# Second layer norm and output tail: more groups hidden in the expert loop, reordered closing groups, and a split final store

A Trainium2 kernel in raw Bass, reviewed for correctness before it was run.

## The reference

~~~python
import numpy as np
import jax
import jax.numpy as jnp
def _softmax(x, axis=-1):
    return jax.nn.softmax(x, axis=axis)
def _gelu(x):
    return jax.nn.gelu(x, approximate=True)
def _silu(x):
    return jax.nn.silu(x)
def _sigmoid(x):
    return jax.nn.sigmoid(x)
def _layernorm(x, axis=-1, eps=1e-05):
    m = jnp.mean(x, axis=axis, keepdims=True)
    v = jnp.var(x, axis=axis, keepdims=True)
    return (x - m) / jnp.sqrt(v + eps)
def _scatter_add(tgt, idx, src, axis=0):
    return tgt.at[idx].add(src)
def _segment_sum(src, seg, n):
    return jax.ops.segment_sum(src, seg, n)
kernel_name = 'mk_seq_postln_d1_jaxref_r4_feef26'
def setup_inputs(seed: int=0):
    np.random.seed(seed)
    _w = jnp.asarray
    def _L0_attn_setup():
        import jax, jax.numpy as jnp
        import numpy as np
        B, N, C = (8, 1024, 256)
        key = jax.random.key(seed)
        k1, k2, k3 = jax.random.split(key, 3)
        x = jax.random.normal(k1, (B, N, C), dtype=jnp.float32)
        w_qkv = jax.random.normal(k2, (3 * C, C), dtype=jnp.float32) * C ** (-0.5)
        w_conv1 = jax.random.normal(k3, (C,), dtype=jnp.float32) * C ** (-0.5)
        return {'x': x, 'w_qkv': w_qkv, 'w_conv1': w_conv1}
    _L0_attn_in = _L0_attn_setup()
    def _L0_ffn_setup():
        import jax, jax.numpy as jnp
        import numpy as np
        D = 256
        H = 192
        E = 8
        K = 2
        NS = 2
        ROUTE_SCALE = 1.0
        def _gated_mlp(x, w1, w2):
            h = x @ w1.T
            y, g = jnp.split(h, 2, axis=-1)
            return y * jax.nn.silu(g) @ w2.T
        key = jax.random.key(seed)
        ks = jax.random.split(key, 6)
        s = 0.02
        return {'x': jax.random.normal(ks[0], (2, 256, D), jnp.float32), 'gate_w': jax.random.normal(ks[1], (E, D), jnp.float32) * s, 'W1': jax.random.normal(ks[2], (E, 2 * H, D), jnp.float32) * s, 'W2': jax.random.normal(ks[3], (E, D, H), jnp.float32) * s, 'Ws1': jax.random.normal(ks[4], (2 * NS * H, D), jnp.float32) * s, 'Ws2': jax.random.normal(ks[5], (D, NS * H), jnp.float32) * s}
    _L0_ffn_in = _L0_ffn_setup()
    _d = {'L0_attn_x': _L0_attn_in['x'], 'L0_attn_w_qkv': _L0_attn_in['w_qkv'], 'L0_attn_w_conv1': _L0_attn_in['w_conv1'], 'L0_ffn_gate_w': _L0_ffn_in['gate_w'], 'L0_ffn_W1': _L0_ffn_in['W1'], 'L0_ffn_W2': _L0_ffn_in['W2'], 'L0_ffn_Ws1': _L0_ffn_in['Ws1'], 'L0_ffn_Ws2': _L0_ffn_in['Ws2']}
    _x0 = _d['L0_attn_x']
    _d['L0_attn_x'] = jax.random.normal(jax.random.fold_in(jax.random.key(seed), 1), (2, 2048, 256), dtype=_x0.dtype)
    del _x0
    return _d
def reference(L0_attn_x, L0_attn_w_qkv, L0_attn_w_conv1, L0_ffn_gate_w, L0_ffn_W1, L0_ffn_W2, L0_ffn_Ws1, L0_ffn_Ws2):
    def _L0_attn_ref(x, w_qkv, w_conv1):
        import jax, jax.numpy as jnp
        import numpy as np
        B, N, C = (8, 1024, 256)
        b, n, c = x.shape
        scale = c ** (-0.5)
        qkv = jnp.einsum('bnc,dc->bnd', x, w_qkv)
        q = qkv[..., :c]
        k = qkv[..., c:2 * c]
        v = qkv[..., 2 * c:]
        agent = jnp.einsum('bnc,c->bn', q, w_conv1)
        agent_attn = jax.nn.softmax(jnp.einsum('bn,bnc->bc', agent * scale, k), axis=-1)
        agent_v = jax.nn.softmax(jnp.einsum('bc,bnc->bn', agent_attn, v), axis=-1)
        agent_v = jnp.einsum('bn,bnc->bc', agent_v, v)
        agent_tok = jax.nn.softmax(agent[:, :, None], axis=-1)
        return agent_tok * agent_v[:, None, :]
    def _L0_ffn_ref(x, gate_w, W1, W2, Ws1, Ws2):
        import jax, jax.numpy as jnp
        import numpy as np
        D = 256
        H = 192
        E = 8
        K = 2
        NS = 2
        ROUTE_SCALE = 1.0
        def _gated_mlp(x, w1, w2):
            h = x @ w1.T
            y, g = jnp.split(h, 2, axis=-1)
            return y * jax.nn.silu(g) @ w2.T
        x_shape = x.shape
        xf = x.reshape(-1, D)
        T = xf.shape[0]
        scores = jax.nn.softmax((xf @ gate_w.T).astype(jnp.float32), axis=-1)
        top_vals, top_idx = jax.lax.top_k(scores, K)
        weights = (top_vals * ROUTE_SCALE).astype(x.dtype)
        w_dense = jnp.zeros((T, E), x.dtype).at[jnp.arange(T)[:, None], top_idx].set(weights)
        h = jnp.einsum('td,ehd->teh', xf, W1)
        y, g = jnp.split(h, 2, axis=-1)
        eo = jnp.einsum('teh,edh->ted', y * jax.nn.silu(g), W2)
        z = jnp.einsum('te,ted->td', w_dense, eo)
        z = z + _gated_mlp(xf, Ws1, Ws2)
        return z.reshape(x_shape)
    x = L0_attn_x
    x = _layernorm(x + _L0_attn_ref(x, L0_attn_w_qkv, L0_attn_w_conv1), axis=-1)
    x = _layernorm(x + _L0_ffn_ref(x, L0_ffn_gate_w, L0_ffn_W1, L0_ffn_W2, L0_ffn_Ws1, L0_ffn_Ws2), axis=-1)
    return x
_drawn_inputs = setup_inputs
def setup_inputs(seed=0):
    import zlib
    import numpy as np
    out = dict(_drawn_inputs(seed))
    spreads = {}
    factors = {'L0_ffn_gate_w': 8.0,
     'L0_ffn_W1': 8.0,
     'L0_ffn_W2': 8.0,
     'L0_ffn_Ws1': 2.875,
     'L0_ffn_Ws2': 2.794}
    for name, (base, spread) in spreads.items():
        noise = np.random.default_rng([zlib.crc32(name.encode()), seed]).standard_normal(out[name].shape)
        drawn = base * np.exp(spread * noise) if base else spread * noise
        out[name] = jnp.asarray(drawn.astype(out[name].dtype))
    for name, factor in factors.items():
        out[name] = (out[name] * factor).astype(out[name].dtype)
    return out
~~~

## The kernel before

This version passed the check below.

Parts that the change does not touch are left out, as marked.

~~~python
from contextlib import ExitStack
import numpy as np
import concourse.bass as bass
import concourse.mybir as mybir
F32 = mybir.dt.float32
F32R = mybir.dt.float32r
I32 = mybir.dt.int32
BF16 = mybir.dt.bfloat16
ALU = mybir.AluOpType
ACT = mybir.ActivationFunctionType
AX = mybir.AxisListType
RMAX = bass.bass_isa.ReduceOp.max
RADD = bass.bass_isa.ReduceOp.add
P = 128
B, N, C = 2, 2048, 256
TB = N // P
NT = B * TB
KC = C // P
E, K, H = 8, 2, 192
F = 2 * H
HS = 384
MC = HS // P
G = 4
GT = G * P
NG = NT // G
NP = NG // 2
EPS = 1e-5
SCALE = float(C) ** -0.5
CAP = B * N + P
BLOCKS = (K * B * N + E * (P - 1)) // P
NBK = -(-BLOCKS // 4) * 4
PAIRS = NBK // 2
IDLE = NBK - K * B * N // P
ROWS = E * CAP + IDLE * P
CX = C + 2 + E
DUMMY = K * B * N
OUTS = DUMMY + NBK * P
HR = H - P
RING = 1536
FULL = 24
FULL_AFTER = 4
CLOSED = 5
CLOSED_PAIRS = -(-((K * CLOSED * GT + E * (P - 1)) // P) // 2)
HIDDEN = 2
COMBINE = CLOSED_PAIRS + 7
assert FULL * P <= K * FULL_AFTER * GT - E * (P - 1) and FULL % 4 == 0
def post_norm_layer(nc, x, w_qkv, w_kv_t, w_conv, gate_t, w1_t, w2_t, ws1_t, ws2_t, out):
    rows_in = nc.dram_tensor("rows_in", [ROWS, CX], F32, kind="Internal").ap()
    rows_out = nc.dram_tensor("rows_out", [OUTS, C], F32, kind="Internal").ap()
    with ExitStack() as ctx:
        def sb(name, shape, dt=F32):
            return ctx.enter_context(nc.sbuf_tensor(name, shape, dt))
        def sem(name):
            return ctx.enter_context(nc.semaphore(name))
        def pair(name):
            return [sem(f"{name}_even"), sem(f"{name}_odd")]
        xs = sb("xs", [P, NT, C])
        w1hi, w1lo = (sb(f"w1{n}", [P, E, KC, F], F32R) for n in ("hi", "lo"))
        w2hi, w2lo = (sb(f"w2{n}", [P, E, C], F32R) for n in ("hi", "lo"))
        w2rhi, w2rlo = (sb(f"w2r{n}", [P, E, C], F32R) for n in ("hi", "lo"))
        ws1hi, ws1lo = (sb(f"ws1{n}", [P, KC, 2 * HS], F32R) for n in ("hi", "lo"))
        ws2hi, ws2lo = (sb(f"ws2{n}", [P, MC, C], F32R) for n in ("hi", "lo"))
        x2 = [sb(f"x2_{n}", [P, G, CX]) for n in range(2)]
        xthi, xtlo = (sb(f"xt{n}", [P, KC, GT], F32R) for n in ("hi", "lo"))
        hthi, htlo = (sb(f"ht{n}", [P, MC, GT], F32R) for n in ("hi", "lo"))
        mix = sb("mix", [P, 4, GT])
        stage = sb("stage", [P, 2, 3072])
        ones = sb("ones", [P, P])
        ident = sb("ident", [P, P])
        gatef = sb("gatef", [P, KC, E])
        gate = sb("gate", [P, KC, 2, E], F32R)
        wcol = sb("wcol", [P, KC])
        epst = sb("epst", [P, 1])
        tok = sb("tok", [P, B, TB])
        tok2 = sb("tok2", [P, B, TB])
        lv = sb("lv", [P, B, TB])
        att = sb("att", [P, C])
        small = sb("small", [P, B, 8])
        bst = sb("bst", [P, G, 6])
        mv = sb("mv", [P, NT, 2])
        rstd = sb("rstd", [P, NT])
        minus = sb("minus", [P, NT])
        row0 = sb("row0", [P, C])
        junk = sb("junk", [P, 2, C])
        sums1 = sb("sums1", [P, C])
        rowsum = sb("rowsum", [P, NT])
        nmean = sb("nmean", [P, NT])
        square = sb("square", [P, NT])
        vareps = sb("vareps", [P, NT])
        rough = sb("rough", [P, NT])
        half = sb("half", [P, G])
        rn = sb("rn", [P, 2, G])
        slot = sb("slot", [P, NT, K], I32)
        token = sb("token", [P, NT])
        row = sb("row", [P, 4])
        spare = sb("spare", [P, NBK])
# ... lines 97 to 111 left out
        trib = sb("trib", [P, P], BF16)
        ln2t = sb("ln2t", [P, 5, NT])
        ebase = sb("ebase", [P, E])
        jota = sb("jota", [P, NBK])
# ... lines 116 to 133 left out
        bank = ctx.enter_context(nc.psum_tensor("bank", [P, 8, 512], F32))
# ... lines 135 to 154 left out
        ring = [work[:, n * RING:(n + 1) * RING] for n in range(3)]
        padded = work[:, 3 * RING:3 * RING + B * TB * 32].rearrange("p (b t m) -> p b t m", b=B, m=32)
        wvt = work[:, 3 * RING + B * TB * 32:4 * RING].rearrange("p (k c) -> p k c", k=KC)
        agent = padded[:, :, :, 0]
        by = [work[:, at_y + n * 2 * C:at_y + (n + 1) * 2 * C] for n in range(4)]
# ... lines 160 to 163 left out
        bhlo = [htlof[:, n * 2 * P:(n + 1) * 2 * P].rearrange("p (b t) -> p b t", b=2) for n in range(2)]
        ln2 = [ln2t[:, n] for n in range(5)]
        tokf = tok[:].rearrange("p b t -> p (b t)")
        bank_x, bank_h = banks[0:2], [bank[:, 2 + 2 * n:4 + 2 * n] for n in range(2)]
        bank_t, bank_y = banks[6], banks[7]
        s_x = [sem(f"x_loaded{n}") for n in range(NG)]
        s_wq, s_wk, s_wv, s_wvt, s_gate = (sem(f"{n}_loaded") for n in ("wq", "wk", "wv", "wv_t", "gate"))
        s_raw = [sem(f"raw_loaded{n}") for n in range(10)]
# ... lines 172 to 174 left out
        s_a, s_apsum = sem("conv_spread"), sem("agent_row")
        s_dve, s_pe, s_act = ([sem(f"att{b}_{n}") for b in range(B)] for n in ("vector", "tensor", "scalar"))
        s_dot = sem("token_dots")
        s_tsh, s_tex, s_trc, s_tok = (sem(f"token_{n}") for n in ("shift", "exp", "reciprocal", "softmax"))
        s_add, s_nm, s_sq = sem("att_added"), sem("ln1_mean"), sem("ln1_squares")
        s_row0, s_row1 = sem("value_row0"), sem("value_row1")
        s_x2, s_xtp, s_xhi, s_xt = sem("x2"), sem("x2t_psum"), sem("x2t_hi"), sem("x2t")
        s_rs, s_vareps = sem("ln1_rstd"), sem("ln1_var_eps")
        s_lg, s_m = sem("logits"), sem("chosen")
        s_pos, s_slot, s_sc = sem("positions"), sem("slots"), pair("scattered")
        s_lsum, s_top8, s_idx, s_sel, s_place, s_tmp = (
            sem(f"route_{n}") for n in ("logits", "top8", "index", "masks", "places", "terms"))
        s_newton = [sem(f"ln1_newton{n}") for n in range(4)]
        s_h, s_sg, s_pr = sem("hidden_psum"), sem("silu"), sem("product")
        s_hhi, s_ht = sem("hidden_hi"), sem("hidden")
        s_z = [sem(f"shared_psum{u}") for u in range(2)]
        s_zev = [sem(f"shared_added{u}") for u in range(2)]
        s_tb, s_tbl, s_pack = sem("table_steps"), sem("block_table"), sem("experts_packed")
        s_ends = sem("ends_of_regions")
        s_same, s_row, s_to = sem("second_choices"), sem("block_rows"), sem("block_places")
        s_ld = [sem(f"rows_loaded{n}") for n in range(4)]
        s_bxp, s_bxhi, s_bx = sem("rows_t_psum"), sem("rows_t_hi"), sem("rows_t")
        s_bh, s_bsg, s_bpr = sem("expert_hidden"), sem("expert_silu"), sem("expert_product")
        s_bhp, s_bhhi, s_bht = sem("expert_ht_psum"), sem("expert_ht_hi"), sem("expert_ht")
        s_by, s_byev = sem("expert_out"), sem("expert_row")
        s_st = [sem(f"rows_stored{n}") for n in range(4)]
        s_below, s_tanh, s_weight = sem("logits_below"), sem("tanh"), sem("row_weights")
        s_soft = [sem(f"row_{n}") for n in ("denominators", "reciprocals", "exps", "sums", "shares", "seconds")]
        s_got = [sem(f"results_added{q}") for q in range(NG)]
        s_bst, s_var, s_std = sem("ln2_sums"), sem("ln2_stats"), sem("ln2_std")
        s_vare, s_rough = sem("ln2_var_eps"), sem("ln2_rough")
        s_n = [sem(f"ln2_newton{n}") for n in range(5)]
        s_shift = sem("ln2_shift")
        s_fin, s_out, s_tick = sem("ln2_ready"), sem("out_stored"), sem("wait_taken")
        block = ctx.enter_context(nc.Block())
        DVE = ["g_row", "g", "max", "rcp", "col", "lmax", "mrow", "neg", "prcp", "s_row", "s"]
        PE = ["g", "g_spread", "logits", "col", "r", "lmax_t", "lmax_b", "psum", "s_spread", "value"]
        SCALAR = ["exp", "p"]
        def dve(name):
            return 1 + DVE.index(name)
        def pe_at(name):
            return 1 + PE.index(name)
        def act_at(name):
            return 1 + SCALAR.index(name)
        LN_AHEAD = 2
        EARLY = 10
        DOTS = ([("agent", 0, t) for t in range(TB)] + [("agent", 1, t) for t in range(EARLY)]
                + [("logit", 0, t) for t in range(TB)] + [("agent", 1, t) for t in range(EARLY, TB)]
                + [("logit", 1, t) for t in range(TB)])
        def dot_at(kind, b, t):
            return 1 + DOTS.index((kind, b, t))
        token_bank, max_bank, sum_bank = (banks[5], banks[3]), (banks[6], banks[3]), (banks[7], banks[3])
        def hidden(g, m):
            return MC * g + m
        def buf(g, m):
            return hidden(g, m) % 2
        def pairs(step):
            for j in range(PAIRS + 2):
                step(j, lambda d, j=j: j + d if 0 <= j + d < PAIRS else None)
        def parts(s1, s2, a, b, r):
            return ([s1[:].rearrange("p k f -> p (k f)"), s2[:].rearrange("p m c -> p (m c)")]
                    + [a[:, 2 * n:2 * n + 2].rearrange("p e k f -> p (e k f)") for n in range(4)]
                    + [w[:, 4 * n:4 * n + 4].rearrange("p e c -> p (e c)") for w in (b, r) for n in range(2)])
        HI = parts(ws1hi, ws2hi, w1hi, w2hi, w2rhi)
        LO = parts(ws1lo, ws2lo, w1lo, w2lo, w2rlo)
        PIECES = len(HI)
        DMAS = [1, 1, 2, 2, 2, 2, 1, 1, 2, 2]
        RAW = [ring[n % 3][:, 0:HI[n].shape[1]] for n in range(PIECES)]
        @block.sync
        def _(sp):
            def load_x(q):
                b, t = q * G // TB, q * G % TB
                sp.dma_start(xs[:, q * G:(q + 1) * G, :],
                             x[b].rearrange("(p j) c -> p j c", j=TB)[:, t:t + G, :]).then_inc(s_x[q], 16)
            def room_for(n):
                if n >= 3:
# ... lines 251 to 256 left out
            sp.dma_start(wv, w_qkv[2 * C:3 * C].rearrange("(k p) c -> p k c", p=P)).then_inc(s_wv, 16)
            for q in range(NP, NG):
                load_x(q)
            sp.dma_start(RAW[0].rearrange("p (k f) -> p k f", k=KC),
# ... lines 261 to 277 left out
                    sp.dma_start(RAW[8 + n][h * HR:(h + 1) * HR].rearrange("p (e c) -> p e c", e=4),
                                 w2_t[4 * n:4 * n + 4, P:H].rearrange("e p c -> p e c")).then_inc(s_raw[8 + n], 16)
            sp.wait_ge(s_mem, 2)
            for n in range(IDLE):
                sp.dma_start(rows_in[E * CAP + n * P:E * CAP + (n + 1) * P, :], clear[:]).then_inc(s_pad, 16)
            def load_rows(j):
                if j >= 4:
                    sp.wait_ge(s_bxp, j - 3)
                    sp.wait_ge(s_to, (j - 4) // 2 + 1)
                for b in (2 * j, 2 * j + 1):
                    r = sp.value_load(brow[0:1, b:b + 1], min_val=0, max_val=ROWS - P)
                    sp.dma_start(xq[j // 2 % 2][:, b % 4], rows_in[bass.ds(r, P), :]).then_inc(s_ld[j % 4], 16)
            sp.wait_ge(s_wlo, PIECES)
            for n in range(2):
                sp.wait_ge(s_sc[n], 16 * K * G * (FULL_AFTER // 2))
            sp.wait_ge(s_tbl, 1)
            for j in range(4):
                load_rows(j)
            sp.wait_ge(s_ends, 1)
            for e in range(E):
                r = sp.value_load(zrow[0:1, e:e + 1], min_val=0, max_val=ROWS - P)
                sp.dma_start(rows_in[bass.ds(r, P), :], clear[:]).then_inc(s_pad, 16)
            for j in range(4, FULL // 2):
                load_rows(j)
            for n in range(2):
                sp.wait_ge(s_sc[n], 16 * K * G * NP)
            sp.wait_ge(s_pad, 16 * (IDLE + E))
            sp.wait_ge(s_tbl, 2)
            for j in range(FULL // 2, PAIRS):
                load_rows(j)
            for q in range(NG):
                sp.wait_ge(s_fin, 2 * q + 2)
                sp.dma_start(out[q * G // TB].rearrange("(p j) c -> p j c", j=TB)[:, q * G % TB:q * G % TB + G, :],
                             xs[:, q * G:(q + 1) * G, :]).then_inc(s_out, 16)
            sp.wait_ge(s_out, 16 * NG)
        @block.gpsimd
        def _(pool):
            pool.memset(ones[:], 1.0).then_inc(s_mem, 1)
            pool.memset(ident[:], 0.0)
            pool.memset(epst[:], EPS)
            pool.memset(padded, 0.0).then_inc(s_zero, 1)
            pool.memset(chosen[:], 0.0)
            pool.memset(onesb[:], 1.0)
            pool.memset(half[:], -0.5)
            pool.memset(tri, 1.0)
            pool.memset(clear[:, 0:C], 0.0)
            pool.memset(clear[:, C:CX], float(OUTS)).then_inc(s_mem, 1)
            pool.wait_ge(s_mem, 2)
            pool.affine_select(out=ident[:], in_=ident[:], compare_op=ALU.not_equal, fill=1.0, base=0,
                               pattern=[[-1, P]], channel_multiplier=1)
            pool.affine_select(out=tri, in_=tri, compare_op=ALU.is_gt, fill=0.0, base=0,
                               pattern=[[1, P]], channel_multiplier=-1).then_inc(s_mem, 1)
            pool.wait_ge(s_mem, 3)
            pool.tensor_copy(trib[:], tri)
            pool.iota(begin[:], [[CAP, E]], base=0, channel_multiplier=0, allow_small_or_imprecise_dtypes=True)
            pool.iota(ebase[:], [[CAP, E]], base=0, channel_multiplier=0, allow_small_or_imprecise_dtypes=True)
            pool.iota(eota[:], [[1, E]], base=0, channel_multiplier=0, allow_small_or_imprecise_dtypes=True)
            pool.iota(jota[:], [[1, NBK]], base=0, channel_multiplier=0, allow_small_or_imprecise_dtypes=True)
            pool.iota(token[:], [[N, B], [1, TB]], base=0, channel_multiplier=TB,
                      allow_small_or_imprecise_dtypes=True)
            pool.iota(spare[:], [[P, NBK]], base=DUMMY, channel_multiplier=1, allow_small_or_imprecise_dtypes=True)
            pool.iota(thr[:], [[P, NT]], base=0, channel_multiplier=0,
                      allow_small_or_imprecise_dtypes=True).then_inc(s_set, 1)
            def low(n):
                pool.wait_ge(s_whi, n + 1)
                pool.tensor_tensor(LO[n], RAW[n], HI[n].bitcast(F32), ALU.subtract).then_inc(s_wlo, 1)
            def token_shift(b):
                pool.wait_ge(s_dot, dot_at("agent", b, TB - 1))
                pool.tensor_tensor(tok2[:, b, :], agent[:, b, :], agent[:, b, :], ALU.subtract).then_inc(s_tsh, 1)
            def token_softmax(b):
                pool.wait_ge(s_trc, b + 1)
                pool.tensor_tensor(tok[:, b, :], tok[:, b, :], tok2[:, b, :], ALU.mult).then_inc(s_tok, 1)
            def rough_rstd(g):
                tiles = slice(g * G, (g + 1) * G)
                pool.wait_ge(s_sq, (g + 1) * G)
                pool.tensor_scalar(vareps[:, tiles], square[:, tiles], 1.0 / C, EPS, ALU.mult, ALU.add).then_inc(s_vareps, 1)
                pool.wait_ge(s_vareps, g + 1)
                pool.tensor_tensor(rough[:, tiles], vareps[:, tiles], half[:], ALU.pow).then_inc(s_newton[0], 1)
            token_shift(0)
            token_softmax(0)
# ... lines 358 to 373 left out
            low(9)
            for q in range(NG):
                pool.wait_ge(s_slot, q + 1)
                for t in range(G):
                    for k in range(K):
                        pool.indirect_dma_start(
                            rows_in[0:E * CAP, :], bass.IndirectOffsetOnAxis(slot[:, q * G + t, k:k + 1], 0),
                            x2[q % 2][:, t, :], None).then_inc(s_sc[q % 2], 16)
                if q + 2 < NG:
                    rough_rstd(q + 2)
            results = rows_out[0:DUMMY].rearrange("(k b p j) c -> k b p j c", k=K, b=B, p=P)
# ... lines 385 to 389 left out
            def rough_rstd2(q):
                tiles = slice(q * G, (q + 1) * G)
                pool.wait_ge(s_var, 2 * q + 2)
                pool.tensor_scalar(ln2[0][:, tiles], mv[:, tiles, 1], EPS, None, ALU.add).then_inc(s_vare, 1)
                pool.wait_ge(s_vare, q + 1)
                pool.tensor_tensor(ln2[1][:, tiles], ln2[0][:, tiles], half[:], ALU.pow).then_inc(s_rough, 1)
            ADDS = [(0, 0), (1, 0), (0, 1)]
            for q in range(2, CLOSED):
                ADDS += [(q, 0), (q - 1, 1)]
            ADDS += [(CLOSED - 1, 1)]
            for j in range(PAIRS):
# ... lines 401 to 409 left out
                if j == CLOSED_PAIRS:
                    for n in range(4):
                        pool.wait_ge(s_st[n], 32 * (CLOSED_PAIRS // 4))
                    for u in range(2):
                        pool.wait_ge(s_zev[u], CLOSED)
                if 0 <= j - CLOSED_PAIRS < len(ADDS):
                    add_results(*ADDS[j - CLOSED_PAIRS])
            for n in range(4):
                pool.wait_ge(s_st[n], 32 * (PAIRS // 4))
            for u in range(2):
                pool.wait_ge(s_zev[u], NG)
            for k in range(K):
                for q in range(CLOSED, NG):
                    add_results(q, k)
        @block.scalar
        def _(act):
# ... lines 426 to 437 left out
            def value_exp(b):
                act.wait_ge(s_dve[b], dve("neg"))
                act.activation(agent[:, b, :], lv[:, b, :], ACT.Exp, bias=small[:, b, 5:6],
                               accum_out=small[:, b, 6:7]).then_inc(s_act[b], 1)
            def statistics(g):
                tiles = slice(g * G, (g + 1) * G)
                act.wait_ge(s_add, (g + 1) * G)
                act.activation(nmean[:, tiles], rowsum[:, tiles], ACT.Copy, scale=-1.0 / C).then_inc(s_nm, 1)
                act.wait_ge(s_nm, g + 1)
                for t in range(g * G, (g + 1) * G):
# ... lines 448 to 467 left out
            def normalise(g):
# ... lines 469 to 472 left out
                for t in range(G):
                    tile = g * G + t
                    ins = act.activation(x2[g % 2][:, t, 0:C], xs[:, tile, :], ACT.Identity,
                                         bias=minus[:, tile:tile + 1], scale=rstd[:, tile:tile + 1])
                ins.then_inc(s_x2, 1)
            def rows_hi(g):
                for k in range(KC):
# ... lines 480 to 492 left out
            high(8)
            statistics(1)
            high(9)
            act.preload_act_table(ACT.Silu)
            for g in range(NG):
                silu(g, 0)
                hidden_hi(g, 0)
                silu(g, 1)
                if g + 1 < NG:
                    normalise(g + 1)
                hidden_hi(g, 1)
                silu(g, 2)
                hidden_hi(g, 2)
                if g + 1 < NG:
                    rows_hi(g + 1)
                else:
# ... lines 509 to 512 left out
                if g == 1:
                    act.wait_ge(s_pe[1], pe_at("value"))
                    act.activation(att[:], banks[3][:, 0:C], ACT.Copy).then_inc(s_row1, 1)
                if g + LN_AHEAD < NG:
                    statistics(g + LN_AHEAD)
            def finish_tiles(q, tiles):
                act.wait_ge(s_shift, q + 1)
                for t in tiles:
                    ins = act.activation(xs[:, t, :], xs[:, t, :], ACT.Identity, bias=ln2[4][:, t:t + 1],
                                         scale=ln2[3][:, t:t + 1])
                ins.then_inc(s_fin, 1)
            def halves(q, h):
                return range(q * G + 2 * h, q * G + 2 * h + 2)
            def step(i, at):
                if (j := at(1)) is not None:
                    block_hi(j)
                if (j := at(0)) is not None:
                    act.wait_ge(s_bh, j + 1)
                    act.activation(bsg[j % 2], bank_h[j % 2][:, :, H:F], ACT.Silu).then_inc(s_bsg, 1)
                if (j := at(-1)) is not None:
                    act.wait_ge(s_bhp, j + 1)
                    act.activation(bhhi[j % 2].rearrange("p b k t -> p (b k t)"), bank_t, ACT.Copy).then_inc(s_bhhi, 1)
                if (j := at(0)) is not None and j % 2 == 0:
                    act.wait_ge(s_below, j // 2 + 1)
                    act.activation(tanh[:], below[:], ACT.Tanh, scale=0.5).then_inc(s_tanh, 1)
                if (j := at(-2)) is not None:
                    act.wait_ge(s_by, j + 1)
                    if j >= 4:
                        act.wait_ge(s_st[j % 4], 32 * (j // 4))
                    act.wait_ge(s_weight, j // 2 + 1)
                    for b in range(2):
                        at_w = 2 * (j % 2) + b
                        ins = act.activation(by[j % 4][:, b * C:(b + 1) * C], bank_y[:, b * C:(b + 1) * C], ACT.Copy,
                                             scale=weight[:, j // 2 % 2, at_w:at_w + 1])
                    ins.then_inc(s_byev, 1)
                if 0 <= (n := i - COMBINE - 4) < 2 * HIDDEN:
                    finish_tiles(n // 2, halves(n // 2, n % 2))
            pairs(step)
            for n in range(PAIRS + 2 - COMBINE - 4, 2 * HIDDEN):
                finish_tiles(n // 2, halves(n // 2, n % 2))
            act.preload_act_table(ACT.Sqrt)
            std = ln2[0]
            for q in range(HIDDEN, NG):
                tiles = slice(q * G, (q + 1) * G)
                act.wait_ge(s_var, 2 * q + 2)
                act.activation(std[:, tiles], mv[:, tiles, 1], ACT.Sqrt, bias=epst[:]).then_inc(s_std, 1)
                for h in range(2):
                    finish_tiles(q, halves(q, h))
        @block.tensor
        def _(pe):
            pe.wait_ge(s_wq, 32)
            pe.wait_ge(s_a, 1)
            for k in range(KC):
                mm = pe.matmul(banks[0][:, 0:C], first[:, k * P:(k + 1) * P], wq[:, k, :],
                               start=(k == 0), stop=(k == KC - 1))
            mm.then_inc(s_apsum, 1)
            def weighted_sum(bank, b, tiles, kind=None):
                for t in tiles:
                    if kind:
                        pe.wait_ge(s_dot, dot_at(kind, b, t))
                    q = slice(t % 4 * 32, t % 4 * 32 + 32)
                    mm = pe.matmul(bank[q, 0:C], padded[:, b, t, :], xs[:, b * TB + t, :], start=(t < 4),
                                   stop=(t >= TB - 4))
                return mm
            def rows_to_columns(at, rows):
                for k in range(KC):
                    mm = pe.matmul(at[:, k * P:(k + 1) * P], rows[:, k * P:(k + 1) * P], ones[:], start=True, stop=True)
                return mm
            def with_matrix(row, spread, matrix):
                for k in range(KC):
                    mm = pe.matmul(row, spread[:, k * P:(k + 1) * P], matrix[:, k, :], start=(k == 0), stop=(k == KC - 1))
                return mm
            def channel_logits(b):
                pe.wait_ge(s_dve[b], dve("g_row"))
                rows_to_columns(banks[3][:, 0:C], grow[b]).then_inc(s_pe[b], 1)
                pe.wait_ge(s_dve[b], dve("g"))
                pe.wait_ge(s_wk, 16)
                with_matrix(banks[4][:, 0:C], wide[b], wkt).then_inc(s_pe[b], 1)
# ... lines 591 to 606 left out
            def token_sums(b):
                pe.wait_ge(s_act[b], act_at("p"))
                weighted_sum(sum_bank[b], b, range(TB))
                pe.matmul(sum_bank[b][:, 2 * C - 2:2 * C], ones[:], small[:, b, 6:7].broadcast_to([P, 2]), start=True,
                          stop=True).then_inc(s_pe[b], 1)
# ... lines 612 to 614 left out
            def value(b, at):
                pe.wait_ge(s_dve[b], dve("s"))
                pe.wait_ge(s_wvt, 16)
                with_matrix(at, tall[b], wvt).then_inc(s_pe[b], 1)
            weighted_sum(banks[1], 0, range(TB), "agent").then_inc(s_pe[0], 1)
            channel_logits(0)
            token_row(0)
# ... lines 622 to 624 left out
            token_sums(0)
            weighted_sum(banks[2], 1, range(EARLY, TB), "agent").then_inc(s_pe[1], 1)
            spread_token_sums(0, banks[3][:, 0:C])
            value(0, banks[6][:, 0:C])
# ... lines 629 to 724 left out
            pe.wait_ge(s_wlo, PIECES)
            pe.wait_ge(s_slot, NG)
            def step(i, at):
                if (j := at(1)) is not None:
                    block_transposes(j)
                if (j := at(0)) is not None:
# ... lines 731 to 734 left out
                    if j == 1:
                        for u in range(2):
                            pe.wait_ge(s_zev[u], NG)
                    pe.wait_ge(s_bx, j + 1)
                    steps = [(bx, w, k) for bx, w in ((bxhi, w1hi), (bxlo, w1hi), (bxhi, w1lo)) for k in range(KC)]
# ... lines 740 to 769 left out
        def _(vec):
            vec.wait_ge(s_wq, 32)
            vec.wait_ge(s_mem, 1)
            for k in range(KC):
                ins = vec.tensor_scalar(first[:, k * P:(k + 1) * P], ones[:], wcol[:, k:k + 1], None, ALU.mult)
            ins.then_inc(s_a, 1)
            def dots(row, dst, kind, b, tiles):
                for t in tiles:
                    tile = b * TB + t
# ... lines 779 to 782 left out
                    vec.tensor_tensor_reduce(junk[:, nth % 2, :], xs[:, tile, :], row, 1.0, 0.0, ALU.mult, ALU.add,
                                             dst[:, b, t:t + 1]).then_inc(s_dot, 1)
            def agents(b, tiles):
                dots(banks[0][:, 0:C], agent, "agent", b, tiles)
            def token_logits(b, tiles):
                vec.wait_ge(s_pe[b], pe_at("r"))
                dots(token_bank[b][:, 0:C], lv, "logit", b, tiles)
# ... lines 790 to 805 left out
            def lane_max(b):
                vec.wait_ge(s_dot, dot_at("logit", b, TB - 1))
                vec.tensor_reduce(small[:, b, 2:3], lv[:, b, :], AX.X, ALU.max).then_inc(s_dve[b], 1)
            def token_max(b):
# ... lines 810 to 829 left out
            def inverse_std(g):
                tiles = slice(g * G, (g + 1) * G)
                vec.wait_ge(s_newton[0], g + 1)
                vec.tensor_tensor(rn[:, 1, :], rough[:, tiles], rough[:, tiles], ALU.mult).then_inc(s_newton[1], 1)
                vec.wait_ge(s_newton[1], g + 1)
                vec.tensor_tensor(rn[:, 1, :], vareps[:, tiles], rn[:, 1, :], ALU.mult).then_inc(s_newton[2], 1)
                vec.wait_ge(s_newton[2], g + 1)
                vec.tensor_scalar(rn[:, 1, :], rn[:, 1, :], -0.5, 1.5, ALU.mult, ALU.add).then_inc(s_newton[3], 1)
                vec.wait_ge(s_newton[3], g + 1)
                vec.tensor_tensor(rstd[:, tiles], rough[:, tiles], rn[:, 1, :], ALU.mult).then_inc(s_rs, 1)
                vec.wait_ge(s_rs, 2 * g + 1)
                vec.tensor_tensor(minus[:, tiles], nmean[:, tiles], rstd[:, tiles], ALU.mult).then_inc(s_rs, 1)
            def layer_norm(g, part):
                row = banks[6][:, 0:C] if g < 2 else row0[:] if g < NP else att[:]
# ... lines 844 to 884 left out
            def rows_lo(g):
                for k in range(KC):
                    vec.wait_ge(s_xhi, KC * g + k + 1)
                    ins = vec.tensor_tensor(xtlo[:, k, :], banks[k][:], xthi[:, k, :].bitcast(F32), ALU.subtract)
                ins.then_inc(s_xt, 1)
            def route(g):
                row = x2[g % 2]
# ... lines 892 to 896 left out
                for t in range(G):
                    ins = vec.max(row[:, t, C + 2:CX], logits[:, t, :])
                ins.then_inc(s_top8, 1)
                vec.wait_ge(s_top8, g + 1)
                vec.sem_inc(s_tick, 1)
                for t in range(G):
                    ins = vec.max_index(i8[:, t, :], row[:, t, C + 2:CX], logits[:, t, :])
                ins.then_inc(s_idx, 1)
                vec.tensor_copy(row[:, :, C:C + 1], token[:, g * G:(g + 1) * G].unsqueeze(2))
                vec.wait_ge(s_idx, g + 1)
                for k in range(K):
                    ins = vec.tensor_tensor(sel[:, k], eota[:].unsqueeze(1).broadcast_to([P, G, E]),
                                            i8[:, :, k:k + 1].broadcast_to([P, G, E]), ALU.is_equal)
                ins.then_inc(s_sel, 1)
                vec.tensor_copy(row[:, :, C + 1:C + 2], i8[:, :, 1:2])
                vec.wait_ge(s_sel, g + 1)
                vec.tensor_tensor(chosen[:, 0:G * E].rearrange("p (t e) -> p t e", t=G), sel[:, 0], sel[:, 1],
                                  ALU.add).then_inc(s_m, 1)
            def slots(g):
# ... lines 916 to 919 left out
                for k in range(K):
                    ins = vec.tensor_tensor(sel[:, k], sel[:, k], slotf[:], ALU.mult)
                ins.then_inc(s_tmp, 1)
                vec.tensor_tensor(begin[:], begin[:], banks[2][:, 64 + G * E:64 + (G + 1) * E], ALU.add)
                vec.wait_ge(s_tmp, g + 1)
                for k in range(K):
                    with nc.allow_low_precision(reason="row numbers below 2**24: exact"):
                        ins = vec.tensor_reduce(slot[:, g * G:(g + 1) * G, k:k + 1], sel[:, k], AX.X, ALU.add)
                ins.then_inc(s_slot, 1)
            steps = [0]
            def table(ins):
                steps[0] += 1
                ins.then_inc(s_tb, 1)
                vec.wait_ge(s_tb, steps[0])
            count, blocks, last, first_of = (tc[:, n, :] for n in range(4))
# ... lines 935 to 938 left out
            REST = NBK - FULL
# ... lines 940 to 1019 left out
            def group(g):
# ... lines 1021 to 1037 left out
                if g + 1 == NG:
                    vec.wait_ge(s_slot, NG)
                    vec.tensor_copy(zrow[:], begin[0:1, :]).then_inc(s_ends, 1)
                hidden_lo(g, 1)
# ... lines 1042 to 1100 left out
            def step(i, at):
# ... lines 1102 to 1120 left out
                if i == 2:
                    rest_rows()
                if 0 <= (n := i - COMBINE) < 2 * HIDDEN:
                    statistics(n // 2, n % 2)
                if (n := i - COMBINE - 3) % 2 == 0 and 0 <= n // 2 < HIDDEN:
                    scale_and_shift(n // 2)
            def statistics(q, h):
                vec.wait_ge(s_got[q], 16 * K)
                for t in (2 * h, 2 * h + 1):
                    ins = vec.bn_stats(bst[:, t, :], xs[:, q * G + t, :])
                ins.then_inc(s_bst, 1)
                vec.wait_ge(s_bst, 2 * q + h + 1)
                for t in (2 * h, 2 * h + 1):
                    ins = vec.bn_aggr(mv[:, q * G + t, :], bst[:, t, :])
                ins.then_inc(s_var, 1)
            def scale_and_shift(q):
                tiles = slice(q * G, (q + 1) * G)
                mean, var = mv[:, tiles, 0], mv[:, tiles, 1]
                std, rough, work, fine, shift = (a[:, tiles] for a in ln2)
                if q < HIDDEN:
                    vec.wait_ge(s_rough, q + 1)
                else:
                    vec.wait_ge(s_std, q + 1 - HIDDEN)
                    vec.reciprocal(rough, std).then_inc(s_n[0], 1)
                    vec.wait_ge(s_n[0], q + 1 - HIDDEN)
                vec.tensor_tensor(work, rough, rough, ALU.mult).then_inc(s_n[1], 1)
                vec.wait_ge(s_n[1], q + 1)
                vec.scalar_tensor_tensor(work, var, EPS, work, ALU.add, ALU.mult).then_inc(s_n[2], 1)
                vec.wait_ge(s_n[2], q + 1)
                vec.tensor_scalar(work, work, -0.5, 1.5, ALU.mult, ALU.add).then_inc(s_n[3], 1)
                vec.wait_ge(s_n[3], q + 1)
                vec.tensor_tensor(fine, rough, work, ALU.mult).then_inc(s_n[4], 1)
                vec.wait_ge(s_n[4], q + 1)
                vec.scalar_tensor_tensor(shift, mean, -1.0, fine, ALU.mult, ALU.mult).then_inc(s_shift, 1)
            pairs(step)
            for q in range(HIDDEN, NG):
                for h in range(2):
                    statistics(q, h)
                scale_and_shift(q)
def kernel(**inputs):
    import concourse.bacc as bacc
    from concourse.bass_utils import run_bass_kernel_spmd
    def laid(a, *axes):
        return np.ascontiguousarray(np.transpose(inputs[a], axes) if axes else inputs[a])
    nc = bacc.Bacc("TRN2", target_bir_lowering=False, num_devices=1)
    arrays = {
        "x": laid("L0_attn_x"),
        "w_qkv": laid("L0_attn_w_qkv"),
        "w_kv_t": np.ascontiguousarray(np.transpose(inputs["L0_attn_w_qkv"])[:, C:]),
        "w_conv": np.ascontiguousarray(np.reshape(inputs["L0_attn_w_conv1"], (KC, P)).T),
        "gate_t": laid("L0_ffn_gate_w", 1, 0),
        "w1_t": laid("L0_ffn_W1", 0, 2, 1),
        "w2_t": laid("L0_ffn_W2", 0, 2, 1),
        "ws1_t": laid("L0_ffn_Ws1", 1, 0),
        "ws2_t": laid("L0_ffn_Ws2", 1, 0),
    }
    args = [nc.dram_tensor(n, a.shape, mybir.dt.from_np(a.dtype), kind="ExternalInput").ap() for n, a in arrays.items()]
    out = nc.dram_tensor("out", (B, N, C), F32, kind="ExternalOutput").ap()
    post_norm_layer(nc, *args, out)
    r = run_bass_kernel_spmd(nc, [arrays], core_ids=[0])
    return r.results[0]["out"]
~~~

## The change

The change shortens the kernel's tail. It raises `HIDDEN` to 3, so that the statistics of one more group of four tiles overlap the expert pairs, with trailing loops to finish whatever does not fit in those trips. The remaining groups are software-pipelined: except at group 4, the statistics and square roots of the next group are issued before the current group is scaled. In the last group, ScalarE finishes two tiles while VectorE finishes the other two, and each half is stored as soon as it is ready.

~~~diff
--- before.py
+++ after.py
@@ -40,9 +40,9 @@
 FULL = 24
 FULL_AFTER = 4
 CLOSED = 5
 CLOSED_PAIRS = -(-((K * CLOSED * GT + E * (P - 1)) // P) // 2)
-HIDDEN = 2
+HIDDEN = 3
 COMBINE = CLOSED_PAIRS + 7
 assert FULL * P <= K * FULL_AFTER * GT - E * (P - 1) and FULL % 4 == 0
 def post_norm_layer(nc, x, w_qkv, w_kv_t, w_conv, gate_t, w1_t, w2_t, ws1_t, ws2_t, out):
     rows_in = nc.dram_tensor("rows_in", [ROWS, CX], F32, kind="Internal").ap()
@@ -201,9 +201,9 @@
         s_below, s_tanh, s_weight = sem("logits_below"), sem("tanh"), sem("row_weights")
         s_soft = [sem(f"row_{n}") for n in ("denominators", "reciprocals", "exps", "sums", "shares", "seconds")]
         s_got = [sem(f"results_added{q}") for q in range(NG)]
         s_bst, s_var, s_std = sem("ln2_sums"), sem("ln2_stats"), sem("ln2_std")
-        s_vare, s_rough = sem("ln2_var_eps"), sem("ln2_rough")
+        s_vare, s_rough, s_last = sem("ln2_var_eps"), sem("ln2_rough"), sem("last_tiles_ready")
         s_n = [sem(f"ln2_newton{n}") for n in range(5)]
         s_shift = sem("ln2_shift")
         s_fin, s_out, s_tick = sem("ln2_ready"), sem("out_stored"), sem("wait_taken")
         block = ctx.enter_context(nc.Block())
@@ -304,13 +304,20 @@
             sp.wait_ge(s_pad, 16 * (IDLE + E))
             sp.wait_ge(s_tbl, 2)
             for j in range(FULL // 2, PAIRS):
                 load_rows(j)
-            for q in range(NG):
+            def store(t, tiles):
+                b, j = t // TB, t % TB
+                sp.dma_start(out[b].rearrange("(p j) c -> p j c", j=TB)[:, j:j + tiles, :],
+                             xs[:, t:t + tiles, :]).then_inc(s_out, 16)
+            for q in range(NG - 1):
                 sp.wait_ge(s_fin, 2 * q + 2)
-                sp.dma_start(out[q * G // TB].rearrange("(p j) c -> p j c", j=TB)[:, q * G % TB:q * G % TB + G, :],
-                             xs[:, q * G:(q + 1) * G, :]).then_inc(s_out, 16)
-            sp.wait_ge(s_out, 16 * NG)
+                store(q * G, G)
+            sp.wait_ge(s_fin, 2 * NG - 1)
+            store(NT - G, 2)
+            sp.wait_ge(s_last, 1)
+            store(NT - 2, 2)
+            sp.wait_ge(s_out, 16 * (NG + 1))
         @block.gpsimd
         def _(pool):
             pool.memset(ones[:], 1.0).then_inc(s_mem, 1)
             pool.memset(ident[:], 0.0)
@@ -550,15 +557,24 @@
             pairs(step)
             for n in range(PAIRS + 2 - COMBINE - 4, 2 * HIDDEN):
                 finish_tiles(n // 2, halves(n // 2, n % 2))
             act.preload_act_table(ACT.Sqrt)
-            std = ln2[0]
-            for q in range(HIDDEN, NG):
+            def deviations(q):
                 tiles = slice(q * G, (q + 1) * G)
                 act.wait_ge(s_var, 2 * q + 2)
-                act.activation(std[:, tiles], mv[:, tiles, 1], ACT.Sqrt, bias=epst[:]).then_inc(s_std, 1)
-                for h in range(2):
-                    finish_tiles(q, halves(q, h))
+                act.activation(ln2[0][:, tiles], mv[:, tiles, 1], ACT.Sqrt, bias=epst[:]).then_inc(s_std, 1)
+            for q in range(HIDDEN, CLOSED):
+                deviations(q)
+            for q in range(HIDDEN, CLOSED):
+                finish_tiles(q, halves(q, 0))
+                finish_tiles(q, halves(q, 1))
+            deviations(CLOSED)
+            for q in range(CLOSED, NG):
+                if q + 1 < NG:
+                    deviations(q + 1)
+                finish_tiles(q, halves(q, 0))
+                if q + 1 < NG:
+                    finish_tiles(q, halves(q, 1))
         @block.tensor
         def _(pe):
             pe.wait_ge(s_wq, 32)
             pe.wait_ge(s_a, 1)
@@ -1151,13 +1167,27 @@
                 vec.wait_ge(s_n[3], q + 1)
                 vec.tensor_tensor(fine, rough, work, ALU.mult).then_inc(s_n[4], 1)
                 vec.wait_ge(s_n[4], q + 1)
                 vec.scalar_tensor_tensor(shift, mean, -1.0, fine, ALU.mult, ALU.mult).then_inc(s_shift, 1)
+            def both(q):
+                statistics(q, 0)
+                statistics(q, 1)
             pairs(step)
-            for q in range(HIDDEN, NG):
-                for h in range(2):
-                    statistics(q, h)
+            for n in range((PAIRS + 4 - COMBINE - 3) // 2, HIDDEN):
+                scale_and_shift(n)
+            for q in range(HIDDEN, CLOSED):
+                both(q)
+            for q in range(HIDDEN, CLOSED):
                 scale_and_shift(q)
+            both(CLOSED)
+            for q in range(CLOSED, NG):
+                if q + 1 < NG:
+                    both(q + 1)
+                scale_and_shift(q)
+            vec.wait_ge(s_shift, NG)
+            for t in range(NT - 2, NT):
+                ins = vec.tensor_scalar(xs[:, t, :], xs[:, t, :], ln2[3][:, t:t + 1], ln2[4][:, t:t + 1], ALU.mult, ALU.add)
+            ins.then_inc(s_last, 1)
 def kernel(**inputs):
     import concourse.bacc as bacc
     from concourse.bass_utils import run_bass_kernel_spmd
     def laid(a, *axes):
~~~

## The check

The check is the build for the chip, then a run in the instruction-level simulator with its race detector on. The run must end, and the outputs must be finite and agree with the reference within bounds. The ways it can end:

A. it passes
B. a data race: two accesses to the same memory (SBUF, PSUM or DRAM) that nothing orders, a PSUM bank conflict among them
C. a semaphore race: a wait that different increments can meet, or an increment or clear that is not ordered with a wait and can change what the wait sees
D. deadlock or hang: instructions wait on each other for ever, whether the build finds the cycle, the simulator stops, or the run times out
E. NaN or inf turns up in an output or on the way
F. wrong values: finite, but they differ from the reference by more than the check allows
G. a read of memory that was never written or still holds another tile's data, or an access out of bounds
H. the build refuses the kernel: no space, an operand or instruction that the hardware rules do not allow, or a check of the builder such as low-precision accumulation
I. the chip stops the program with an error

## The review, before the run

**Constants.** `BLOCKS` = 9208//128 = 71, so `NBK` = 72 and `PAIRS` = 36. `CLOSED_PAIRS` = 24 (47 blocks, halved and rounded up), so `COMBINE` = 31. `pairs(step)` runs i = 0..37.

**Riskiest: which trips run each hidden stage.**
- VectorE statistics use n = i − 31 < 6, which gives i = 31..36. Groups 0, 1 and 2 are all covered, and `s_var` reaches 6.
- VectorE `scale_and_shift` uses n = i − 34, even. i = 34 gives group 0 and i = 36 gives group 1. Group 2 would need i = 38, which does not exist.
- The trailing loop meant to catch it is `range((PAIRS + 4 - COMBINE - 3) // 2, HIDDEN)`. Its start is (36 + 4 − 31 − 3)//2 = 6//2 = 3, so it is `range(3, 3)`, which is empty. Four values of n (0..3) fit in the loop, which is two groups, so the start should be 2. The formula rounds up once too often when the count is even.
- The later loops start at `HIDDEN` = 3, so no visible call performs `scale_and_shift(2)`. With `HIDDEN = 2` both hidden groups fitted, so the old code needed no trailing loop.

**Consequence.**
- ScalarE's `finish_tiles` uses n = i − 35. It runs n = 0..2 inside the loop and n = 3, 4, 5 after it.
- At n = 4, `finish_tiles(2, …)` executes `act.wait_ge(s_shift, q + 1)`, that is `s_shift` ≥ 3. Groups 0 and 1 have raised it only to 2.
- VectorE goes on to `both(3)` and `both(4)`, then `scale_and_shift(3)`, which waits for `s_std` ≥ 1.
- That increment comes from `deviations(3)`, which ScalarE issues only after `finish_tiles(2)`. ScalarE waits for VectorE and VectorE waits for ScalarE.
- Breaking that cycle would not help. `s_n[1]` would be 3 after group 3's multiply, while the code waits for `q + 1` = 4.
- SP stops at `s_fin` ≥ 6 with only 4 counted.

**GpSimd.** The calls of `rough_rstd2` are in omitted lines of a loop with j ≤ 35. Group 2's `s_var` = 6 arrives at VectorE's i = 36, so that call also deserves suspicion. The hang does not depend on it.

**Rest of the tail, supposing group 2 were scaled.**
- `s_std`: `deviations` runs in order 3, 4, 5, 6, 7, and the waits `q + 1 - HIDDEN` are 1..5. They match, and `s_n[0]` matches likewise.
- The interleaving has no cycle of its own: `both(q + 1)` precedes `scale_and_shift(q)` and `deviations(q + 1)` precedes `finish_tiles(q)`, except at q = 4, where both orders are reversed.
- `s_fin`: groups 0..6 give 14 and the first half of group 7 gives 15 = `2 * NG - 1`.
- `s_last` covers tiles 30 and 31, which only VectorE finishes. The earlier wait `s_shift` ≥ 8 orders its reads of `ln2[3]` and `ln2[4]`.
- `s_out`: 7 + 1 + 1 stores match `16 * (NG + 1)`. Tiles 28–29 and 30–31 map to the right rows of `out[1]`.
- `bst` reuse stays on VectorE's queue, with `s_bst` waits between the alternating halves. The counts 2q + h + 1 follow the new order.
- `ln2[0]`: GpSimd writes tiles of groups below 3 and ScalarE those from 3 up, so they are disjoint.
- `xs`: `s_got[q]` orders the accumulated results before `bn_stats`.
- `add_results(2, 1)` is issued at j = 30, before VectorE needs group 2 at i = 35.
- One extra semaphore stays below the 256 on the core that the Trainium skill gives in its overview page, of which some are reserved. The operands of the new `tensor_scalar` are fp32 `[P, 1]` scalars, which is legal.

Nothing new before the stall produces a race, a NaN or a wrong value. All new memory accesses before it are ordered.

**Least trusted place:** the start of the trailing `scale_and_shift` range.

Chances: A 2%, B 1%, C 1%, D 94%, E 0.5%, F 0.5%, G 0.5%, H 0.5%, I 0%.

Forecast: D.

## The result

The version deadlocked.

~~~text
DeadlockException: Deadlock detected!
simulate(): machine quiescent with 29 timeline(s) still parked — deadlock:
  core 0 I-1296: parked on SemWait { wait: SyncWait { sync_type: semaphore, id: 235, ant_name: Some("ln2_ready"), wait_mode: sem_ge_imm, wait_value: Some(6), wait_reg: None }, receive_overhead_ns: 0 }
  core 0 I-2665: parked on SemWait { wait: SyncWait { sync_type: semaphore, id: 234, ant_name: Some("ln2_shift"), wait_mode: sem_ge_imm, wait_value: Some(3), wait_reg: None }, receive_overhead_ns: 8 }
  core 0 I-2666: parked on DeviceAcquire { device: Engine { engine: Activation, component: WAIT_STAGE }, role: OTHER, parts: DeviceParts { mask: 65535, mode: 0 } }
  core 0 I-2668: parked on DeviceAcquire { device: Engine { engine: Activation, component: WAIT_STAGE }, role: OTHER, parts: DeviceParts { mask: 65535, mode: 0 } }
  core 0 I-2669: parked on DeviceAcquire { device: Engine { engine: Activation, component: WAIT_STAGE }, role: OTHER, parts: DeviceParts { mask: 65535, mode: 0 } }
  core 0 I-2670: parked on DeviceAcquire { device: Engine { engine: Activation, component: WAIT_STAGE }, role: OTHER, parts: DeviceParts { mask: 65535, mode: 0 } }
  core 0 I-2672: parked on DeviceAcquire { device: Engine { engine: Activation, component: WAIT_STAGE }, role: OTHER, parts: DeviceParts { mask: 65535, mode: 0 } }
  core 0 I-2674: parked on DeviceAcquire { device: Engine { engine: Activation, component: WAIT_STAGE }, role: OTHER, parts: DeviceParts { mask: 65535, mode: 0 } }
  core 0 I-2676: parked on DeviceAcquire { device: Engine { engine: Activation, component: WAIT_STAGE }, role: OTHER, parts: DeviceParts { mask: 65535, mode: 0 } }
  core 0 I-2677: parked on DeviceAcquire { device: Engine { engine: Activation, component: WAIT_STAGE }, role: OTHER, parts: DeviceParts { mask: 65535, mode: 0 } }
  core 0 I-2683: parked on DeviceAcquire { device: Engine { engine: Activation, component: ISSUE_QUEUE }, role: OTHER, parts: DeviceParts { mask: 65535, mode: 0 } }
  core 0 I-9037: parked on SemWait { wait: SyncWait { sync_type: semaphore, id: 225, ant_name: Some("ln2_std"), wait_mode: sem_ge_imm, wait_value: Some(1), wait_reg: None }, receive_overhead_ns: 7 }
  core 0 I-9039: parked on DeviceAcquire { device: Engine { engine: DVE, component: WAIT_STAGE }, role: OTHER, parts: DeviceParts { mask: 65535, mode: 0 } }
  core 0 I-9041: parked on DeviceAcquire { device: Engine { engine: DVE, component: WAIT_STAGE }, role: OTHER, parts: DeviceParts { mask: 65535, mode: 0 } }
  c
~~~

## The repair

A later version passed the same check. Against the failing version:

~~~diff
--- before.py
+++ after.py
@@ -1166,19 +1166,19 @@
                 vec.tensor_scalar(work, work, -0.5, 1.5, ALU.mult, ALU.add).then_inc(s_n[3], 1)
                 vec.wait_ge(s_n[3], q + 1)
                 vec.tensor_tensor(fine, rough, work, ALU.mult).then_inc(s_n[4], 1)
                 vec.wait_ge(s_n[4], q + 1)
                 vec.scalar_tensor_tensor(shift, mean, -1.0, fine, ALU.mult, ALU.mult).then_inc(s_shift, 1)
             def both(q):
                 statistics(q, 0)
                 statistics(q, 1)
             pairs(step)
-            for n in range((PAIRS + 4 - COMBINE - 3) // 2, HIDDEN):
+            for n in range((PAIRS + 1 - COMBINE - 3) // 2 + 1, HIDDEN):
                 scale_and_shift(n)
             for q in range(HIDDEN, CLOSED):
                 both(q)
             for q in range(HIDDEN, CLOSED):
                 scale_and_shift(q)
             both(CLOSED)
             for q in range(CLOSED, NG):
                 if q + 1 < NG:
                     both(q + 1)
~~~

## Why

**The fault.** VectorE's `step` scales a hidden group under `if (n := i - COMBINE - 3) % 2 == 0 and 0 <= n // 2 < HIDDEN`. `PAIRS` is 36 and `COMBINE` is 31, and `pairs` runs i = 0..37. So n goes no higher than 37 − 34 = 3, and the even values 0 and 2 give `scale_and_shift(0)` at i = 34 and `scale_and_shift(1)` at i = 36.

The line meant to do the rest is `for n in range((PAIRS + 4 - COMBINE - 3) // 2, HIDDEN):`. Its start is 6 // 2 = 3, so it is `range(3, 3)` and empty. The loops after it begin at `HIDDEN`, which is now 3. Nothing calls `scale_and_shift(2)`. With `HIDDEN = 2` both hidden groups fell inside the loop and no trailing call was needed.

**How the message comes about.** In code order, ScalarE runs `finish_tiles` for n = 0..2 inside `pairs` and for n = 3, 4, 5 after it. n = 4 is group 2, which begins with `act.wait_ge(s_shift, q + 1)`, a wait for 3. `preload_act_table` and `deviations(3)`, the first increment of `s_std`, stand after it.

VectorE, in code order, passes the empty loop, `both(3)` and `both(4)`. It then reaches `scale_and_shift(3)`, whose first act is `vec.wait_ge(s_std, q + 1 - HIDDEN)`, a wait for 1. The next `s_shift` increment is the last line of that same call.

ScalarE therefore waits for VectorE's third `s_shift`, and VectorE waits for ScalarE's first `s_std`. The tool reports these as `ln2_shift` with value 3 and `ln2_std` with value 1. SP waits for `ln2_ready` with value 6, which is q = 2 in its store loop. Groups 0 and 1 have counted only 4. The shown `DeviceAcquire` entries are instructions queued behind the two parked engines.

Moving `deviations(3)` ahead of `finish_tiles(2)` would not help (not run). Group 3's first multiply would bring `s_n[1]` to 3, while the next line waits for `q + 1` = 4.

**The repair.** It changes one line, to `range((PAIRS + 1 - COMBINE - 3) // 2 + 1, HIDDEN)`. `PAIRS + 1 - COMBINE - 3` is 3, the last n of the loop. 3 // 2 = 1 is the last group scaled inside, and adding 1 gives 2. `scale_and_shift(2)` now runs after `pairs(step)` and before group 3, so `s_n[1]` to `s_n[4]` and `s_shift` reach 3 in order.

This is a cure: the missing work is done, and the check, which compares values, passes. The old expression equals the right start when the last n is even and is one too high when it is odd, as here.

**What has nothing to do with it.** The split final store, `s_last`, `deviations`, `both` and the reordered closing groups are the same in the version that passed.

**What the evidence does not settle.** The tool's list is cut off, so the remaining parked timelines are not seen. The call of `rough_rstd2` for group 2 is in omitted lines. The repaired `scale_and_shift(2)` waits for `s_rough` to reach 3 and the run passed, so that call must be made.

## On a chip

Yes, it would hang on a chip too: by the code, two engines wait on semaphore values that no reachable instruction supplies. The Trainium skill, in "Debugging Trainium Hangs", lists an unsatisfiable set of semaphore waits among the causes of a kernel hang, and describes such a run as ending in `NRT_TIMEOUT` or status 1204. No chip run is shown.

## The review in hindsight

The review was right in both cause and letter. The deciding step was to list the trips on which each hidden stage fires, "i = 34 gives group 0 and i = 36 gives group 1. Group 2 would need i = 38, which does not exist", and then to evaluate the trailing range as `range(3, 3)`. It gave the correct start, 2, which is what the repair's expression yields.

It then followed the missing call through both engines' streams and predicted the waits the tool printed: `s_shift` at 3, `s_std` at 1 and SP's `s_fin` at 6. It also closed the new tail's other counts (`s_std`, `s_fin`, `s_last`, `s_out`), and the repaired run, which leaves those lines alone, agrees.

Its remaining suspicion, of GpSimd's `rough_rstd2` for group 2, concerned omitted lines and was marked as not needed for the forecast. The passing run clears it.

## What to carry to other kernels

When a constant moves work from a tail loop into a pipelined loop, list the trips on which every stage fires and evaluate the start of each leftover loop with real numbers. A stage that fires on every second trip, at even indices counted from 0, has its own start for the leftover loop: the last index inside the loop, halved and rounded down, plus one. Check that the inside calls and the leftover calls together cover every index exactly once, because a single skipped producer call can leave cumulative semaphore waits on other engines unmet.
